# A change to a kernel

A Trainium2 kernel in raw Bass. Each change is traced through the code before it is run; then its result is given, and at the end why.

## The inputs

The reference program's inputs, by name, type and shape:

~~~text
x: float32 [4, 1024, 1024]
ctx_512: float32 [4, 1024, 256]
L0_xattn_W_k: float32 [256, 256]
L0_xattn_b_k: float32 [256]
L0_xattn_ln_gamma: float32 [1024]
L0_xattn_ln_beta: float32 [1024]
L0_ffn_gate_w: float32 [1024, 8]
L0_ffn_w1: float32 [8, 1024, 3584]
L0_ffn_w2: float32 [8, 3584, 1024]
L0_ffn_w3: float32 [8, 1024, 3584]
~~~

## The kernel

This version passes the check below. Parts that the changes do not touch are left out, as marked.

~~~python
import concourse.bass as bass
from concourse import mybir
from contextlib import ExitStack
F32 = mybir.dt.float32
F32R = mybir.dt.float32r
I32 = mybir.dt.int32
ALU = mybir.AluOpType
ACT = mybir.ActivationFunctionType
AX = mybir.AxisListType
P = 128
BATCH, SEQ, D = 4, 1024, 1024
CD = 256
E, M = 8, 3584
T = BATCH * SEQ
KT = D // P
MT = M // P
# ... lines 17 to 25 left out
KH = KT // 2
EP = 7
PAIRS = MT // 2
UNITS2 = 2 * PAIRS
PRODUCTS = UNITS2 * EP
# ... lines 31 to 54 left out
def load_first(sp, first, w1, w3, raw13, s_raw13):
    e = sp.value_load(first[0:1, 0:1], min_val=0, max_val=E - 1)
    for a, w in enumerate((w1, w3)):
        sp.dma_start(raw13[a], w[bass.ds(e, 1), :, 0:2 * P].rearrange("e (k p) m -> (e p) k m", p=P)
                     ).then_inc(s_raw13[a], 16)
def attend_and_route(nc, x, ctx_in, W_k, b_k, gamma, beta, gate_w, x1_out, x2_rows, table, meta, first_weights):
    with ExitStack() as st:
        def sb(name, shape, dt=F32):
            return st.enter_context(nc.sbuf_tensor(name, shape, dt))
        def sem(name):
            return st.enter_context(nc.semaphore(name))
# ... lines 66 to 75 left out
        before = sb("before", [P, P])
# ... lines 77 to 177 left out
        def _(sp):
# ... lines 179 to 212 left out
            with sp.Fori(0, BATCH - 1) as b:
# ... lines 214 to 220 left out
        def _(pool):
# ... lines 222 to 231 left out
            step(nc.gpsimd.memset(before[:, :], 1.0))
            step(nc.gpsimd.affine_select(out=before[:, :], in_=before[:, :], compare_op=ALU.is_gt, fill=0.0,
# ... lines 234 to 292 left out
            with pool.Fori(0, BATCH - 1) as b:
# ... lines 294 to 299 left out
        def _(pe):
            def free(n, g0):
                if not (isinstance(g0, int) and g0 + n < RING):
                    pe.wait_ge(s_ev, g0 + n - (RING - 1))
            def turn(n, g0, source):
                free(n, g0)
# ... lines 306 to 308 left out
            def stage(b, g0, n, what, t, last):
# ... lines 310 to 315 left out
                elif what == "kvT":
                    pe.wait_ge(s_ev, g0 + n)
                    for dc in range(2):
                        for jh in range(2):
                            free(n, g0)
# ... lines 321 to 336 left out
                elif what in ("outA", "outB"):
# ... lines 338 to 340 left out
                    free(n, g0)
# ... lines 342 to 368 left out
                elif what == "ranks":
                    pe.wait_ge(s_both, b + 1)
                    pe.matmul(rkp[:, :, :], before[:, :], both[:, :, :], start=True, stop=False)
# ... lines 372 to 392 left out
            with pe.Fori(0, BATCH - 1) as b:
# ... lines 394 to 396 left out
        def _(act):
# ... lines 398 to 447 left out
            with act.Fori(0, BATCH - 1) as b:
# ... lines 449 to 451 left out
        def _(dve):
# ... lines 453 to 455 left out
            def stage(step, b, what, t, turned):
                i = t % 2
                if what == "xstats":
# ... lines 459 to 464 left out
                    for r in range(UNIT):
                        done = V.bn_aggr(mv_a[:, r, :], st_a[:, r, :, :].rearrange("p a s -> p (a s)"))
                    done.then_inc(s_mva, 1)
                elif what == "norm":
# ... lines 469 to 474 left out
                    V.tensor_scalar(pn[:, i, :], xin[:, u, r, :], mv_a[:, r, 0:1], rs_a[:, r:r + 1],
                                    ALU.subtract, ALU.mult).then_inc(s_pn, 1)
# ... lines 477 to 482 left out
                elif what == "scores":
                    dve.wait_ge(s_mvs, b * BT + t + 1)
                    zt = z[:, i, :]
                    V.scalar_tensor_tensor(out=zt, in0=simp[:, i, :], scalar=mv_s[:, i, 0:1], in1=gam[:, :],
                                           op0=ALU.subtract, op1=ALU.mult).then_inc(s_z1, 1)
# ... lines 488 to 504 left out
                elif what == "x2":
# ... lines 506 to 509 left out
                    V.tensor_scalar(x2[:, i, :], x1[:, i, :], mv_b[:, i, 0:1], rs_b[:, i:i + 1],
                                    ALU.subtract, ALU.mult).then_inc(s_x2, 1)
# ... lines 512 to 515 left out
            def choices(step, b):
# ... lines 517 to 522 left out
                V.tensor_tensor(lg[:, :, :], lgp, wide(m1[:, :]), ALU.subtract).then_inc(s_lgr, 1)
# ... lines 524 to 571 left out
            with dve.Fori(0, BATCH - 1) as b:
# ... lines 573 to 576 left out
            step(V.tensor_tensor(cnt, lbase[:, :], ebase[:, :], ALU.subtract))
# ... lines 578 to 585 left out
            step(V.scalar_tensor_tensor(out=odd, in0=nsl, scalar=2.0, in1=units, op0=ALU.mult, op1=ALU.subtract))
# ... lines 587 to 596 left out
            step(V.tensor_tensor(beg, end, nsl, ALU.subtract))
# ... lines 598 to 604 left out
            step(V.tensor_tensor(t_a, s_i, by_slot(beg), ALU.subtract))
            step(V.scalar_tensor_tensor(out=t_b, in0=t_a, scalar=float(2 * HALF), in1=by_slot(odd), op0=ALU.mult,
                                        op1=ALU.subtract))
# ... lines 608 to 612 left out
            step(V.tensor_tensor(t_a, t_a, start, ALU.subtract))
# ... lines 614 to 643 left out
def ring_after(steps):
    size = {"ctxT": 4, "kvT": 4, "kv": 4, "turn1": 2, "outA": 1, "outB": 1, "turn2": 2}
    n, after = 0, {}
    for step in steps:
        n += size.get(step[0], 0)
        after[step] = n
    return n, after
# ... lines 651 to 677 left out
def experts(nc, w1, w3, w2, out, x2_rows, table, meta, raw13, s_raw13):
    with ExitStack() as st:
        def sb(name, shape, dt=F32):
            return st.enter_context(nc.sbuf_tensor(name, shape, dt))
        def sem(name):
            return st.enter_context(nc.semaphore(name))
        hd = nc.dram_tensor("hd", [2 * MT, P, COLS], F32, kind="Internal").ap()
        xh = sb("xh", [P, EP, KH, COLS], F32R)
        xl = sb("xl", [P, EP, KH, COLS], F32R)
        wh = sb("wh", [P, EP * KH * P], F32R)
        wl = sb("wl", [P, EP * KH * P], F32R)
        sums = sb("sums", [P, 4, KH, P])
# ... lines 690 to 695 left out
        id_g = sb("id_g", [P, 10, 2], I32)
# ... lines 697 to 704 left out
        flat13 = [r.rearrange("p k m -> p (k m)") for r in raw13]
# ... lines 706 to 715 left out
        steady = [sums[:, q, :, :] for q in range(4)]
        first_q = [steady, [flat_hid[:, q * HALF:(q + 1) * HALF].rearrange("p (k c) -> p k c", k=KH)
# ... lines 718 to 725 left out
        s_sum = sem("s_sum")
        s_whi = sem("s_whi")
        s_wlo = sem("s_wlo")
# ... lines 729 to 750 left out
        s_ids = sem("s_ids")
# ... lines 752 to 762 left out
        s_xlo = sem("s_xlo")
# ... lines 764 to 777 left out
        def weight_part(a, e):
            if e in SUM_OF:
                return sums[:, SUM_OF[e], :, :]
            mt, kh = {0: (0, 0), 3: (0, 1), 6: (1, 1)}[e]
            return raw13[a][:, kh * KH:(kh + 1) * KH, mt * P:(mt + 1) * P]
        def entry(w, e):
            return w[:, e * HALF:(e + 1) * HALF]
        def by_k(ap):
            return ap.rearrange("p (k c) -> p k c", k=KH)
# ... lines 787 to 790 left out
        def tail(q):
            kh, nh = q % 2, q // 2
            return tiny[:, kh * KH:(kh + 1) * KH, nh * TAIL:(nh + 1) * TAIL]
# ... lines 794 to 798 left out
        def _(sp):
            def load13(e, a, i):
                sp.dma_start(raw13[a], w13v[a][bass.ds(e, 1), :, :, bass.ds(i * (2 * P), 2 * P)].rearrange(
                    "e p k m -> (e p) k m")).then_inc(s_raw13[a], 16)
# ... lines 803 to 810 left out
            def store_hidden(s, i):
                sp.wait_ge(s_hid, s * (PAIRS * 3) + i * 3 + 3)
# ... lines 813 to 818 left out
            def loads(e, s, c, lo, hi):
                with sp.Fori(lo, hi) as i2:
                    for par in range(2):
                        step(e, s, c, i2, par)
            with sp.Fori(0, SLOTS) as s:
                with sp.If(slot_value(sp, 2, s, N8_MOST) > 0):
                    e = slot_value(sp, 0, s, E - 1)
                    e_next = slot_value(sp, 0, s + 1, E - 1)
                    with sp.Fori(0, PAIRS - 1) as i:
                        for a in range(2):
                            sp.wait_ge(s_wlo, s * PRODUCTS + i * (2 * EP) + (a + 1) * EP)
                            load13(e, a, i + 1)
                        store_hidden(s, i)
                    sp.wait_ge(s_hst, s * (PAIRS * 16) + PAIRS * 16)
                    sp.wait_ge(s_wlo, s * PRODUCTS + (PRODUCTS - EP))
                    for par in range(2):
                        load_w2(e, 0, par, par)
                    sp.wait_ge(s_wlo, s * PRODUCTS + PRODUCTS)
                    for par in range(2):
                        load_h(0, par, par)
                    store_hidden(s, PAIRS - 1)
                    loads(e, s, 0, 1, MT // 2 - 1)
                    sp.wait_ge(s_hst, s * (PAIRS * 16) + PAIRS * 16 + 16)
# ... lines 842 to 856 left out
        def _(act):
# ... lines 858 to 861 left out
            def weight_hi(s, i, a, e, fresh=False, first=False):
                if first:
                    pass
                elif fresh:
                    act.wait_ge(s_down, s * (STEPS * 4) + (4 if e == 0 else 8))
                else:
                    act.wait_ge(s_prod, s * PRODUCTS + i * (2 * EP) + a * EP + e + 1)
                if e == 0:
                    act.wait_ge(s_raw13[a], s * (PAIRS * 16) + i * 16 + 16)
                if e in SUM_OF:
                    act.wait_ge(s_sum, s * (PAIRS * 8) + i * 8 + a * 4 + SUM_OF[e] + 1)
                copy(by_k(entry(wh, e)), weight_part(a, e)).then_inc(s_whi, 1)
            def product_done(s, i, a, e):
                act.wait_ge(s_prod, s * PRODUCTS + i * (2 * EP) + a * EP + e + 1 + EP)
            def unit(s, i, a, cols, after):
                g = s * UNITS2 + i * 2 + a
                product_done(s, i, a, 0)
                act.wait_ge(s_v, g + 1)
                copy(in_sbuf(s1, cols), in_psum(b1, cols)).then_inc(s_s1, 1)
                for e in range(EP):
                    if e == 3 and a == 0:
                        product_done(s, i, a, 3)
                        act.wait_ge(s_c11, g + 1)
                        silu(in_sbuf(sil[:, 0], cols), in_psum(b1, cols)).then_inc(s_c11, 1)
                    if e == 5 and a == 0:
                        act.wait_ge(s_c22, g + 1)
                        silu(sil[:, 3, 0:cols], sil[:, 3, 0:cols]).then_inc(s_sil, 1)
                    if e == 6 and a == 0:
                        act.wait_ge(s_c12, g + 2)
                        silu(sil[:, 1, 0:cols], sil[:, 1, 0:cols]).then_inc(s_sil, 1)
                    after(e)
                if a == 0:
                    act.wait_ge(s_c21, g + 2)
                    silu(sil[:, 2, 0:cols], sil[:, 2, 0:cols]).then_inc(s_sil, 1)
            def down_free(s, t, entries):
                if t < 2:
                    act.wait_ge(s_prod, s * PRODUCTS + (UNITS2 - 1) * EP + entries + EP)
# ... lines 899 to 909 left out
            def turned_out(s, c, cols):
                for d in (0, 2):
                    act.wait_ge(s_down, s * (STEPS * 4) + 4 * (c * MT + MT - 1) + d + 1 + 8)
                    act.wait_ge(s_yt, s * 20 + 5 * c + 5)
                    if c == 0:
                        act.wait_ge(s_hid, s * (PAIRS * 3) + PAIRS * 3)
                    copy(in_sbuf(yT[:, d], cols), in_psum(pair[d], cols)).then_inc(s_yta, 1)
            def rows_quads(n, to, side, free=None):
                for q in range(4):
                    act.wait_ge(s_xt, n * 4 + q + 1)
                    if q == 0 and free is not None:
                        act.wait_ge(*free)
# ... lines 922 to 940 left out
            def down_phase(s, cols):
# ... lines 942 to 946 left out
                rows_quads(n, steady, 1, free=(s_wlo, s * PRODUCTS + PRODUCTS))
                for c in range(4):
# ... lines 949 to 954 left out
                    for i in range(3, EP):
                        steps(t + 2 * i, t + 2 * i + 2) if i > 3 else steps(t + 5, t + 8)
                        rows_hi(n + c, c, i, steady)
                    if c == 1:
                        steps(t + 14, t + 15)
                        for i in range(3):
                            tail_hi(s + 1, i)
                        steps(t + 15, t + 16)
                        for i in range(3, EP):
                            tail_hi(s + 1, i)
                        steps(t + 16, t + MT)
                    else:
                        steps(t + 14, t + MT)
                    if c < 3:
                        steps(t + MT, t + MT + 1)
                    else:
                        weight_hi(s + 1, 0, 0, 0, fresh=True)
                    turned_out(s, c, cols)
                    if c < 3:
                        rows_quads(n + c + 1, steady, 1, free=(s_xlo, (n + c + 1) * EP))
                    if c == 0:
                        tail_quads(s + 1)
                for e in range(1, EP):
                    weight_hi(s + 1, 0, 0, e, fresh=True)
            def slot(s, cols):
                with act.Fori(0, PAIRS - 1) as i:
                    silu(free_at_start[:, 15:16], free_at_start[:, 14:15])
                    unit(s, i, 0, cols, lambda e: weight_hi(s, i, 1, e))
                    unit(s, i, 1, cols, lambda e: weight_hi(s, i + 1, 0, e))
                i = PAIRS - 1
                silu(free_at_start[:, 15:16], free_at_start[:, 14:15])
                unit(s, i, 0, cols, lambda e: weight_hi(s, i, 1, e))
                def begin_down(e):
                    if e < 2:
                        w2_hi(s, e)
                    elif e in (3, 4):
                        h_hi(s, e - 3, cols)
                unit(s, i, 1, cols, begin_down)
                down_phase(s, cols)
            act.wait_ge(s_clear, 1)
            for e in range(EP):
                weight_hi(0, 0, 0, e, first=True)
            for c in range(4):
                rows_quads(c, first_q[c % 2], 1 - c % 2,
                           free=((s_wlo, EP) if c == 0 else (s_xlo, (c - 1) * EP) if c > 1 else None))
                for i in range(EP):
                    rows_hi(c, c, i, first_q[c % 2])
            act.wait_ge(s_tt, 1)
            copy(tiny[:, :, :], pair[1][:, 1, :].rearrange("p (k c) -> p k c", k=KT)).then_inc(s_tq, 1)
            for i in range(EP):
                tail_hi(0, i)
            with act.Fori(0, SLOTS) as s:
                width = slot_value(act, 2, s, N8_MOST)
                with act.If(width > 0):
                    with act.If(width > BANK // 8):
                        with act.If(width > WIDTHS[-2] // 8):
                            slot(s, WIDTHS[-1])
                        with act.Else():
                            slot(s, WIDTHS[-2])
                        act.nop()
                    with act.Else():
                        slot(s, BANK)
                    act.nop()
        @block.vector
        def _(dve):
            V = nc.vector
            def less(out, a, b):
                return V.tensor_tensor(out, a, b, ALU.subtract)
            def plus(out, a, b):
                return V.tensor_tensor(out, a, b, ALU.add)
            def weight_sum(s, i, a, n):
                A11, A12, A21, A22 = (raw13[a][:, kh * KH:(kh + 1) * KH, mt * P:(mt + 1) * P]
                                      for mt in range(2) for kh in range(2))
                done = s * (PAIRS * 8) + i * 8 + a * 4
                if n == 0:
                    dve.wait_ge(s_raw13[a], s * (PAIRS * 16) + i * 16 + 16)
                    less(sums[:, 0, :, :], A11, A21).then_inc(s_sum, 1)
                elif n == 1:
                    plus(sums[:, 1, :, :], A21, A22).then_inc(s_sum, 1)
                elif n == 2:
                    dve.wait_ge(s_sum, done + 2)
                    less(sums[:, 2, :, :], sums[:, 1, :, :], A11).then_inc(s_sum, 1)
                else:
                    dve.wait_ge(s_sum, done + 3)
                    less(sums[:, 3, :, :], A12, sums[:, 2, :, :]).then_inc(s_sum, 1)
            def row_sum(n, quads, i):
                x11, x21, x12, x22 = quads
                if i == 0:
                    dve.wait_ge(s_quad, n * 4 + 4)
                    dve.wait_ge(s_xlo, n * EP + 1)
                    less(x11, x12, x11).then_inc(s_xsum, 1)
                elif i == 1:
                    less(x12, x22, x12).then_inc(s_xsum, 1)
                elif i == 2:
                    dve.wait_ge(s_xsum, n * 4 + 1)
                    dve.wait_ge(s_xlo, n * EP + 3)
                    less(x22, x22, x11).then_inc(s_xsum, 1)
                else:
                    dve.wait_ge(s_xsum, n * 4 + 3)
                    less(x21, x21, x22).then_inc(s_xsum, 1)
            def tail_sums(s):
                x11, x21, x12, x22 = (tail(q) for q in range(4))
                dve.wait_ge(s_tq, s + 1)
                dve.wait_ge(s_tlo, s * EP + 3)
                less(x11, x12, x11).then_inc(s_tsum, 1)
                less(x12, x22, x12).then_inc(s_tsum, 1)
                dve.wait_ge(s_tsum, s * 4 + 1)
                less(x22, x22, x11).then_inc(s_tsum, 1)
                dve.wait_ge(s_tsum, s * 4 + 3)
                less(x21, x21, x22).then_inc(s_tsum, 1)
            def weight_lo(s, i, a, e):
                dve.wait_ge(s_whi, s * PRODUCTS + i * (2 * EP) + a * EP + e + 1)
# ... lines 1067 to 1073 stand in the diff
                def gate(q, n):
# ... lines 1075 to 1085 stand in the diff
                    dve.wait_ge(s_c11, g + 1)
                    dve.wait_ge(s_hst, pr * 16 + 16)
                    dve.wait_ge(s_added, s + 1)
                    V.tensor_tensor(in_sbuf(hid[:, 0], cols), in_sbuf(sil[:, 0], cols), in_psum(b1, cols), ALU.mult
                                    ).then_inc(s_c11, 1)
                after(3)
                product_done(s, i, a, 4)
                plus(in_sbuf(v, cols), in_sbuf(s1, cols), in_psum(b2, cols)).then_inc(s_v, 1)
                dve.wait_ge(s_v, g + 2)
                plus(in_sbuf(to[:, 3], cols), in_sbuf(v, cols), in_psum(b4, cols)).then_inc(s_c22, 1)
                after(4)
                if a == 1:
                    dve.wait_ge(s_c22, g + 1)
                    gate(3, 1)
                product_done(s, i, a, 5)
                plus(in_sbuf(to[:, 1], cols), in_sbuf(v, cols), in_psum(b5, cols)).then_inc(s_c12, 1)
                after(5)
                if a == 1:
                    dve.wait_ge(s_c12, g + 2)
                    gate(1, 2)
                product_done(s, i, a, 6)
                dve.wait_ge(s_u2, g + 1)
                plus(in_sbuf(to[:, 2], cols), in_sbuf(u2, cols), in_psum(b4, cols)).then_inc(s_c21, 1)
                after(6)
                if a == 1:
                    dve.wait_ge(s_c21, g + 2)
                    gate(2, 3)
            def w2_lo(s, t):
                par, at = t % 2, t // (3 * MT)
                dve.wait_ge(s_w2hi, s * STEPS + t + 1)
                less(down_w(wl, par), raw2[at][par], down_w(wh, par).bitcast(F32)).then_inc(s_w2lo, 1)
            def h_lo(s, t, cols):
                par, at = t % 2, t // (3 * MT)
                dve.wait_ge(s_hhi, s * STEPS + t + 1)
                less(down_h(wl, par)[:, 0:cols], rawh[at][par][:, 0:cols], down_h(wh, par)[:, 0:cols].bitcast(F32)
                     ).then_inc(s_hlo, 1)
            def turned_out(s, c, cols):
                for d in (1, 3):
                    dve.wait_ge(s_down, s * (STEPS * 4) + 4 * (c * MT + MT - 1) + d + 1 + 8)
                    dve.wait_ge(s_yt, s * 20 + 5 * c + 5)
                    V.tensor_copy(in_sbuf(yT[:, d], cols), in_psum(pair[d], cols)).then_inc(s_ytd, 1)
            def rows_out(s, c, cols):
                nh = c // 2
                dve.wait_ge(s_wt, s + 1)
                if c > 0:
                    dve.wait_ge(s_sc, s * 320 + 80 * c)
                else:
                    dve.wait_ge(s_hst, s * (PAIRS * 16) + PAIRS * 16 + 16)
                for j in range(5 if cols > BANK else 4):
                    dve.wait_ge(s_yt, s * 20 + 5 * c + j + 1 + 5)
                    p = TAIL if j == 4 else P
                    from_ = pair[0][0:p, 1, :] if j == 4 else pair[j][:, 0, :]
                    V.tensor_scalar((ys + [ys_tail[c]])[j][0:p, :], from_, wt_s[0:p, j * 2 + nh:j * 2 + nh + 1], None, ALU.mult
                                    ).then_inc(s_ys, 2 if j == 3 and cols <= BANK else 1)
            def rows_lo(n, c, i, quads):
                e, q, _ = X_PARTS[i]
                dve.wait_ge(s_xhi, n * EP + i + 1)
                cs = slice(c * P, (c + 1) * P)
                less(xl[:, e, :, cs], quads[q], xh[:, e, :, cs].bitcast(F32)).then_inc(s_xlo, 1)
            def tail_lo(s, i):
                e, q, _ = X_PARTS[i]
                dve.wait_ge(s_thi, s * EP + i + 1)
                cs = slice(4 * P, 4 * P + TAIL)
                less(xl[:, e, :, cs], tail(q), xh[:, e, :, cs].bitcast(F32)).then_inc(s_tlo, 1)
            def down_phase(s, cols):
                def steps(lo, hi):
                    for t in range(lo, hi):
                        w2_lo(s, t)
                        h_lo(s, t, cols)
                n = s * 4 + 4
                for c in range(4):
                    t = c * MT
                    steps(t + (2 if c == 0 else 1), t + 4)
                    rows_lo(n + c, c, 0, steady)
                    rows_lo(n + c, c, 1, steady)
                    row_sum(n + c, steady, 0)
                    steps(t + 4, t + 5)
                    rows_lo(n + c, c, 2, steady)
                    steps(t + 5, t + 6)
                    for i in range(1, 4):
                        row_sum(n + c, steady, i)
                        steps(t + 5 + i, t + 6 + i) if i < 3 else None
                    rows_lo(n + c, c, 3, steady)
                    for i in range(4, EP):
                        steps(t + 2 * i, t + 2 * i + 2)
                        rows_lo(n + c, c, i, steady)
                    if c == 1:
                        steps(t + 14, t + 15)
                        for i in range(3):
                            tail_lo(s + 1, i)
                        tail_sums(s + 1)
                        steps(t + 15, t + 16)
                        for i in range(3, EP):
                            tail_lo(s + 1, i)
                        steps(t + 16, t + MT)
                    elif c < 3:
                        steps(t + 14, t + MT)
                    else:
                        steps(t + 14, t + 20)
                        for k in range(4):
                            steps(t + 20 + 2 * k, t + 22 + 2 * k)
                            weight_sum(s + 1, 0, 0, k)
                    if c < 3:
                        steps(t + MT, t + MT + 1)
                    else:
                        weight_lo(s + 1, 0, 0, 0)
                    turned_out(s, c, cols)
                    if c == 3:
                        for e in (1, 2):
                            weight_lo(s + 1, 0, 0, e)
                    rows_out(s, c, cols)
                for e in range(3, EP):
# ... lines 1198 to 1213 stand in the diff
            for i, free in enumerate((s_w2lo, s_hlo)):
                V.memset(free_at_start[:, 4 + i:5 + i], 0.0).then_inc(free, 2)
            V.memset(free_at_start[:, 6:7], 0.0).then_inc(s_ys, 5)
            V.memset(free_at_start[:, 7:8], 0.0).then_inc(s_hst, 16)
            V.memset(flat_sil[:, 2 * D:], 0.0)
            V.memset(flat_hid[:, 2 * D:], 0.0)
            V.memset(free_at_start[:, 14:15], 0.0).then_inc(s_clear, 1)
            A11, A12, A21, A22 = (raw13[0][:, kh * KH:(kh + 1) * KH, mt * P:(mt + 1) * P]
                                  for mt in range(2) for kh in range(2))
            dve.wait_ge(s_raw13[0], 16)
            less(sums[:, 0, :, :], A11, A21).then_inc(s_sum, 1)
            plus(sums[:, 1, :, :], A21, A22).then_inc(s_sum, 1)
            dve.wait_ge(s_sum, 2)
            less(sums[:, 2, :, :], sums[:, 1, :, :], A11).then_inc(s_sum, 1)
            dve.wait_ge(s_sum, 3)
            less(sums[:, 3, :, :], A12, sums[:, 2, :, :]).then_inc(s_sum, 1)
            for e in range(EP):
                weight_lo(0, 0, 0, e)
            for c in range(4):
                for i in range(3):
                    rows_lo(c, c, i, first_q[c % 2])
                for i in range(4):
                    row_sum(c, first_q[c % 2], i)
                for i in range(3, EP):
                    rows_lo(c, c, i, first_q[c % 2])
            for i in range(3):
                tail_lo(0, i)
            tail_sums(0)
            for i in range(3, EP):
                tail_lo(0, i)
            with dve.Fori(0, SLOTS) as s:
                width = slot_value(dve, 2, s, N8_MOST)
                with dve.If(width > 0):
                    with dve.If(width > BANK // 8):
                        with dve.If(width > WIDTHS[-2] // 8):
                            slot(s, WIDTHS[-1])
                        with dve.Else():
                            slot(s, WIDTHS[-2])
                        dve.nop()
                    with dve.Else():
                        slot(s, BANK)
                    dve.nop()
        @block.tensor
        def _(pe):
            def parts_of(n):
                return [(0, 0, n)] if n <= BANK else [(0, 0, n // 2), (1, n // 2, n)]
            def unit(s, u, n):
                g = s * UNITS2 + u
                base = s * PRODUCTS + u * EP
                def product(e, to, begin):
                    pe.wait_ge(s_wlo, base + e + 1)
                    for k in range(KH):
                        ks = slice(k * P, (k + 1) * P)
                        for i, (w, x) in enumerate(((wh, xh), (wh, xl), (wl, xh))):
                            for c, lo, hi in parts_of(n):
                                mm = pe.matmul(to[:, c, 0:hi - lo], entry(w, e)[:, ks], x[:, e, k, lo:hi],
                                               start=begin and k == 0 and i == 0, stop=k == KH - 1 and i == 2,
                                               skip_group_check=True)
                    mm.then_inc(s_prod, 1)
                pe.wait_ge(s_xlo, s * (4 * EP) + 4 * EP)
                pe.wait_ge(s_tlo, s * EP + EP)
                pe.wait_ge(s_ys, s * 20 + 5)
                pe.wait_ge(s_c11, g + 1)
                product(0, b1, True)
                pe.wait_ge(s_c21, g + 1)
                product(1, b4, True)
                pe.wait_ge(s_v, g + 1)
                product(2, b2, True)
                pe.wait_ge(s_s1, g + 1)
                product(3, b1, False)
                pe.wait_ge(s_u2, g + 1)
                product(4, b2, False)
                pe.wait_ge(s_c12, g + 1)
                product(5, b5, True)
                pe.wait_ge(s_c22, g + 1)
                product(6, b4, False)
# ... lines 1290 to 1331 left out
            def turn_rows(xs, side, ready, gathered, count):
                for q in range(4):
                    kh, nh = q % 2, q // 2
# ... lines 1335 to 1337 left out
                    for k in range(KH):
                        at = (kh * KH + k) * P
# ... lines 1340 to 1350 left out
                def turn(j, steps):
                    r = TAIL if j == 4 else P
                    for d in range(4):
                        o = pair[0][0:r, 1, d * P:(d + 1) * P] if j == 4 else pair[j][:, 0, d * P:(d + 1) * P]
                        mm = pe.transpose(o, yT[:, d, j * P:j * P + r], ident[:, :])
                    mm.then_inc(s_yt, steps)
                pe.wait_ge(s_yta, s * 8 + c * 2 + 2)
                pe.wait_ge(s_ytd, s * 8 + c * 2 + 2)
                for j in range(3):
                    turn(j, 1)
                with pe.If(width > BANK // 8):
                    turn(3, 1)
                    turn(4, 1)
                with pe.Else():
                    turn(3, 2)
                pe.nop()
            def slot(s, width):
                with pe.Fori(0, UNITS2) as u:
                    by_width(width, lambda n: unit(s, u, n))
                def read(q):
                    if q == 0:
                        pe.wait_ge(s_c11, s * UNITS2 + UNITS2 + 1)
                        pe.wait_ge(s_c12, s * UNITS2 + UNITS2 + 1)
                        pe.wait_ge(s_c21, s * UNITS2 + UNITS2 + 1)
                turn_rows(xg, 1, read, s_xg, s * 128 + 32)
                with pe.Fori(0, 4) as c:
                    with pe.Fori(0, MT // 2) as i2:
                        by_width(width, lambda n: down(s, c, i2, n))
                    with pe.If(c < 3):
                        def evicted(q):
                            pe.wait_ge((s_yta, s_ytd)[q % 2], s * 8 + c * 2 + q // 2 + 1)
                            pe.wait_ge(s_quad, s * 16 + c * 4 + 16 + q + 1)
                            if q == 3:
                                pe.wait_ge(s_quad, s * 16 + c * 4 + 20 + 1)
                        turn_rows(xg, 1, evicted, s_xg, s * 128 + c * 32 + 64)
                    pe.nop()
                    with pe.If(c == 0):
                        turn_tail(s * 16 + 22, s_xgt, s * 16 + 16)
                    pe.nop()
                    turn_back(s, c, width)
                    with pe.If(c == 0):
                        pe.wait_ge(s_tq, s + 2)
                        pe.nop()
                    pe.nop()
            pe.wait_ge(s_ident, 2)
            for i in range(8):
                for j in range(4):
                    mm = pe.transpose(pair[i // 2][:, i % 2, j * P:(j + 1) * P], ident[:, :], ident[:, :])
                if i == 0:
                    mm.then_inc(s_prod, EP)
                elif i == 1:
                    mm.then_inc(s_down, 8)
                elif i == 2:
                    mm.then_inc(s_yt, 5)
            for c in range(4):
                def ready(q, c=c):
                    if c > 1:
                        pe.wait_ge(s_quad, (c - 2) * 4 + q + 1)
                turn_rows(first_x[c % 2], 1 - c % 2, ready, s_xfirst[c], 32)
            turn_tail(12, s_xfirst[4], 16)
            with pe.Fori(0, SLOTS) as s:
                width = slot_value(pe, 2, s, N8_MOST)
                with pe.If(width > 0):
                    slot(s, width)
                pe.nop()
        @block.gpsimd
        def _(pool):
            G = nc.gpsimd
# ... lines 1419 to 1443 stand in the diff
                               table[bass.ds(place, 8 * P), :].rearrange("(j p h) c -> p j h c", p=P, h=2)
                               ).then_inc(s_ids, 16)
                tails = table[bass.ds(place + 8 * P, 2 * TAIL), :]
                pool.dma_start(id_g[0:TAIL, 8:10, :], tails.rearrange("(p h) c -> p h c", h=2)).then_inc(s_ids, 16)
                for h in range(2):
                    pool.dma_start(id_t[h * TAIL:(h + 1) * TAIL, :], tails.rearrange("(p h) c -> h p c", h=2)[h]
                                   ).then_inc(s_ids, 16)
            def gather(c, xs, done):
                for h in range(2):
                    pool.indirect_dma_start(out=xs[h], out_offset=None, in_=x2_rows,
                                            in_offset=bass.IndirectOffsetOnAxis(ap=id_g[:, 2 * c + h, 0:1], axis=0)
                                            ).then_inc(done, 16)
            def gather_tail(done):
                pool.indirect_dma_start(out=xg_t, out_offset=None, in_=x2_rows,
                                        in_offset=bass.IndirectOffsetOnAxis(ap=id_t[:, 0:1], axis=0)
                                        ).then_inc(done, 16)
            def scatter(s, c, width, ticked):
                nh, dh = c // 2, c % 2
                pool.wait_ge(s_ys, s * 20 + c * 5 + 10)
                tick(ticked)
                def add(j, rows):
                    p = TAIL if j == 4 else P
                    pool.indirect_dma_start(
                        out=out_halves, out_offset=bass.IndirectOffsetOnAxis(ap=rows[0:p], axis=0),
                        in_=(ys + [ys_tail[c]])[j][0:p, :], in_offset=None, compute_op=ALU.add, bounds_check=2 * T - 1,
                        oob_is_err=False).then_inc(s_sc, 16)
                def row(j):
                    return id_s[:, dh, 2 * j + nh:2 * j + nh + 1]
                add(0, row(0))
                add(1, row(1))
                with pool.If(width > 4 * P // 16):
                    add(2, row(2))
                    add(3, row(3))
                with pool.Else():
                    add(2, nowhere[:, 0:1])
                    add(3, nowhere[:, 0:1])
                with pool.If(width > BANK // 8):
                    add(4, row(4))
                with pool.Else():
# ... lines 1483 to 1491 stand in the diff
                pool.wait_ge(s_idp, s * 3 + 1)
                tick(s * 11 + 5)
                for dh in range(2):
                    G.tensor_scalar(id_s[:, dh, :], id_f[:, :], 2.0, float(dh), ALU.mult, ALU.add).then_inc(s_idp, 1)
                pool.wait_ge(s_wt, s + 1)
                pool.wait_ge(s_idp, s * 3 + 3)
                records(s + 1)
                pool.wait_ge(s_ids, s * 64 + 128)
                pool.wait_ge(s_wlo, s * PRODUCTS + (PRODUCTS - EP))
                tick(s * 11 + 6)
                gather(0, xg, s_xg)
                pool.wait_ge(s_c12, s * UNITS2 + UNITS2 + 1)
                pool.wait_ge(s_c21, s * UNITS2 + UNITS2 + 1)
                tick(s * 11 + 7)
                gather_tail(s_xgt)
                for c in range(4):
                    if c < 3:
                        pool.wait_ge(s_xt, s * 16 + 16 + 4 * c + 4)
                        tick(s * 11 + (8, 9, 11)[c])
                        gather(c + 1, xg, s_xg)
# ... lines 1512 to 1518 stand in the diff
            G.memset(ticks[:, :], 0.0).then_inc(s_tick, 1)
            G.iota(nowhere[:, :], [[0, 2]], base=2 * T, channel_multiplier=0).then_inc(s_added, 1)
            pool.wait_ge(s_idz, 1)
            records(0)
            G.memset(ident[:, :], 1.0).then_inc(s_ident, 1)
            pool.wait_ge(s_ident, 1)
            G.affine_select(out=ident[:, :], in_=ident[:, :], compare_op=ALU.is_equal, fill=0.0,
                            base=0, pattern=[[1, P]], channel_multiplier=-1).then_inc(s_ident, 1)
            pool.wait_ge(s_ids, 64)
            tick(0)
            for c in range(2):
                gather(c, first_x[c], s_xfirst[c])
            for c in range(2):
                pool.wait_ge(s_xt, 4 * c + 4)
                tick(c + 1)
                gather(c + 2, first_x[c], s_xfirst[c + 2])
# ... lines 1535 to 1542 stand in the diff
                    slot(s, width)
                pool.nop()
def moe_kernel(nc, x, ctx_in, W_k, b_k, gamma, beta, gate_w, w1, w2, w3, out):
    x2_rows = nc.dram_tensor("x2_rows", [T + 1, D], F32, kind="Internal").ap()
    table = nc.dram_tensor("table", [TAB, 2], I32, kind="Internal").ap()
    with ExitStack() as st:
        meta = st.enter_context(nc.sbuf_tensor("meta", [1, 4, META], I32))
        raw13 = [st.enter_context(nc.sbuf_tensor(f"raw13_{a}", [P, KT, 2 * P], F32))[:, :, :] for a in range(2)]
        s_raw13 = [st.enter_context(nc.semaphore(f"s_raw13_{a}")) for a in range(2)]
        attend_and_route(nc, x, ctx_in, W_k, b_k, gamma, beta, gate_w, out, x2_rows, table, meta,
                         lambda sp, first: load_first(sp, first, w1, w3, raw13, s_raw13))
        experts(nc, w1, w3, w2, out, x2_rows, table, meta, raw13, s_raw13)
_INS = ['x', 'ctx_512', 'L0_xattn_W_k', 'L0_xattn_b_k', 'L0_xattn_ln_gamma', 'L0_xattn_ln_beta', 'L0_ffn_gate_w',
        'L0_ffn_w1', 'L0_ffn_w2', 'L0_ffn_w3']
def kernel(**inputs):
    import numpy as _np
    import concourse.bacc as _bacc
    from concourse.bass_utils import run_bass_kernel_spmd as _run
    nc = _bacc.Bacc("TRN2", target_bir_lowering=False, num_devices=1)
    arrays, args = {}, []
    for name in _INS:
        a = _np.ascontiguousarray(inputs[name])
        arrays[f"in_{name}"] = a
        args.append(nc.dram_tensor(f"in_{name}", a.shape, mybir.dt.from_np(a.dtype), kind="ExternalInput").ap())
    args.append(nc.dram_tensor("out_x", (BATCH, SEQ, D), F32, kind="ExternalOutput").ap())
    moe_kernel(nc, *args)
    r = _run(nc, [arrays], core_ids=[0])
    return r.results[0]["out_x"]
~~~

## The check

Each version is built for the chip and then run in the instruction-level simulator with its race detector on. The run must end, and the outputs must be finite and agree with the reference within bounds. A version can fail by a data race, a semaphore race, a deadlock, NaN or inf, wrong values, a read of memory that it has not written, or a refusal by the build. The simulator fills memory that was never written with NaN and refuses most reads of bytes that still belong to an earlier tile. The race detector takes semaphore waits and drains, with what follows from them, as order. Queue order serves between TensorE's matmuls and transposes, except in the row-tile case below; on another engine it does not order a compute instruction's write after an earlier compute instruction's read, whatever the distance. It also counts as data races, when nothing orders them, two engines on one PSUM bank and 32-partition quadrant, reads included; two matmuls from different row tiles of one tiling mode into one bank and quadrant; and two Pool instructions in which different Q7 cores both read or both write the same 16 partitions, the cores being counted from each operand's start partition. A wait on an engine's compute instruction covers its earlier compute instructions. Most reads of SBUF or PSUM bytes last written under another tensor's name are refused, padding included.

## Change 1, to the kernel above

~~~diff
--- before.py
+++ after.py
@@ -1067,7 +1067,7 @@
                 less(by_k(entry(wl, e)), weight_part(a, e), by_k(entry(wh, e)).bitcast(F32)).then_inc(s_wlo, 1)
             def product_done(s, i, a, e):
                 dve.wait_ge(s_prod, s * PRODUCTS + i * (2 * EP) + a * EP + e + 1 + EP)
-            def unit(s, i, a, cols, after):
+            def unit(s, i, a, cols, after, following):
                 g = s * UNITS2 + i * 2 + a
                 pr = s * PAIRS + i
                 to = (sil, hid)[a]
@@ -1075,11 +1075,15 @@
                     dve.wait_ge(s_sil, pr * 3 + n)
                     V.tensor_tensor(hid[:, q, 0:cols], sil[:, q, 0:cols], hid[:, q, 0:cols], ALU.mult
                                     ).then_inc(s_hid, 1)
+                following(0)
                 after(0)
+                following(1)
                 after(1)
+                following(2)
                 product_done(s, i, a, 2)
                 dve.wait_ge(s_s1, g + 1)
                 plus(in_sbuf(u2, cols), in_sbuf(s1, cols), in_psum(b2, cols)).then_inc(s_u2, 1)
+                following(3)
                 after(2)
                 if a == 1:
                     product_done(s, i, a, 3)
@@ -1198,16 +1202,16 @@
                     weight_lo(s + 1, 0, 0, e)
             def slot(s, cols):
                 with dve.Fori(0, PAIRS - 1) as i:
-                    unit(s, i, 0, cols, lambda e: weight_lo(s, i, 1, e))
-                    unit(s, i, 1, cols, lambda e: weight_lo(s, i + 1, 0, e))
+                    unit(s, i, 0, cols, lambda e: weight_lo(s, i, 1, e), lambda n: weight_sum(s, i, 1, n))
+                    unit(s, i, 1, cols, lambda e: weight_lo(s, i + 1, 0, e), lambda n: weight_sum(s, i + 1, 0, n))
                 i = PAIRS - 1
-                unit(s, i, 0, cols, lambda e: weight_lo(s, i, 1, e))
+                unit(s, i, 0, cols, lambda e: weight_lo(s, i, 1, e), lambda n: weight_sum(s, i, 1, n))
                 def begin_down(e):
                     if e < 2:
                         w2_lo(s, e)
                     elif e in (3, 4):
                         h_lo(s, e - 3, cols)
-                unit(s, i, 1, cols, begin_down)
+                unit(s, i, 1, cols, begin_down, lambda n: None)
                 down_phase(s, cols)
             for i, free in enumerate((s_c11, s_v, s_c12, s_c21)):
                 V.memset(free_at_start[:, i:i + 1], 0.0).then_inc(free, 1)
@@ -1419,25 +1423,6 @@
             def tick(n):
                 pool.wait_ge(s_tick, n + 1)
                 G.tensor_tensor(ticks[:, 0:1], ticks[:, 0:1], ticks[:, 1:2], ALU.add).then_inc(s_tick, 1)
-            def weight_sums(s, i, a, fresh=False):
-                A11, A12, A21, A22 = (raw13[a][:, kh * KH:(kh + 1) * KH, mt * P:(mt + 1) * P]
-                                      for mt in range(2) for kh in range(2))
-                before = s * PRODUCTS + i * (2 * EP) + a * EP - EP
-                done = s * (PAIRS * 8) + i * 8 + a * 4
-                pool.wait_ge(s_raw13[a], s * (PAIRS * 16) + i * 16 + 16)
-                def free(e):
-                    if not fresh:
-                        pool.wait_ge(s_wlo, before + e + 1)
-                free(1)
-                G.tensor_tensor(sums[:, 0, :, :], A11, A21, ALU.subtract).then_inc(s_sum, 1)
-                free(4)
-                G.tensor_tensor(sums[:, 1, :, :], A21, A22, ALU.add).then_inc(s_sum, 1)
-                pool.wait_ge(s_sum, done + 2)
-                free(2)
-                G.tensor_tensor(sums[:, 2, :, :], sums[:, 1, :, :], A11, ALU.subtract).then_inc(s_sum, 1)
-                pool.wait_ge(s_sum, done + 3)
-                free(5)
-                G.tensor_tensor(sums[:, 3, :, :], A12, sums[:, 2, :, :], ALU.subtract).then_inc(s_sum, 1)
             def records(s):
                 place = slot_value(pool, 1, s, E * LIST - 8 * P)
                 pool.dma_start(id_g[:, 0:8, :].rearrange("p (j h) c -> p j h c", h=2),
@@ -1483,9 +1468,7 @@
                     add(4, nowhere[:, 0:1])
                 pool.nop()
             def slot(s, width):
-                with pool.Fori(0, PAIRS - 1) as i:
-                    weight_sums(s, i + 1, 0)
-                    weight_sums(s, i + 1, 1)
+                pool.wait_ge(s_wlo, s * PRODUCTS + EP)
                 tick(s * 11 + 4)
                 G.tensor_copy(wt_s[:, :], id_g[:, :, 1].bitcast(F32)).then_inc(s_wt, 1)
                 G.tensor_copy(id_f[:, :], id_g[:, :, 0]).then_inc(s_idp, 1)
@@ -1512,7 +1495,6 @@
                     if c > 0:
                         scatter(s, c - 1, width, s * 11 + (10, 12, 13)[c - 1])
                 scatter(s, 3, width, s * 11 + 14)
-                weight_sums(s + 1, 0, 1)
                 pool.wait_ge(s_sc, s * 320 + 320)
                 G.tensor_tensor(ticks[:, 2:3], ticks[:, 2:3], ticks[:, 1:2], ALU.add).then_inc(s_added, 1)
             G.iota(id_g[:, :, :], [[0, 10], [0, 2]], base=2 * T, channel_multiplier=0).then_inc(s_idz, 1)
@@ -1535,8 +1517,6 @@
             pool.wait_ge(s_xt, 12)
             tick(3)
             gather_tail(s_xfirst[4])
-            pool.wait_ge(s_xlo, 4 * EP)
-            weight_sums(0, 0, 1)
             with pool.Fori(0, SLOTS) as s:
                 width = slot_value(pool, 2, s, N8_MOST)
                 with pool.If(width > 0):
~~~

### Trace

**1. The diff, hunk by hunk.**
- DVE `unit` gains a parameter `following`.
- `following(0)` to `following(3)` are placed around `after(0)`, `after(1)` and `after(2)`. They write `sums[:, 0..3]`, read `raw13[a]` and increment `s_sum`.
- DVE `slot` passes `weight_sum(s, i, 1, n)` in `unit(i, 0)`, `weight_sum(s, i + 1, 0, n)` in `unit(i, 1)`, and a no-op in the last unit.
- Pool `weight_sums` is removed, with its waits on `s_raw13`, `s_wlo` (the `free(e)` calls) and `s_sum`.
- The Pool `slot` loop is replaced by `pool.wait_ge(s_wlo, s * PRODUCTS + EP)`.
- `weight_sums(s + 1, 0, 1)` at the end of the Pool slot is removed.
- The Pool wait `s_xlo >= 4 * EP` and `weight_sums(0, 0, 1)` before the slots are removed.

**2. Counts of `s_sum`.** MT = 28, PAIRS = 14, PRODUCTS = 28 * 7 = 196. The DVE start adds 4 for (0,0,0). `unit(0,0)` takes it to 8 with (0,0,1), and `unit(0,1)` to 12 with (0,1,0). `unit(13,0)` reaches 13*8+8 = 112 = PAIRS*8. The down phase then does (s+1,0,0), and `unit(0,0)` of the next slot does (s+1,0,1). The formula `s*112 + i*8 + a*4` holds, with DVE now the only incrementer.

**3. Does the order inside a unit deadlock?** The `SUM_OF` table is left out, but the removed `free(1)`, `free(4)`, `free(2)`, `free(5)` show that slots 0, 1, 2, 3 belong to e = 1, 4, 2, 5. `weight_lo(1)` needs ACT's copy 1, hence sum 0, issued in `following(0)`. `weight_lo(2)` needs sum 2, from `following(2)`. Entries 4 and 5 come after `following(3)`. SP's load of `raw13[0]` for i+1 needs `s_wlo` of (i,0), produced in the unit before. No cycle appears.

**4. Is a raw13 load able to overwrite what a sum reads?** `load13(e, a, i + 1)` waits for `s_wlo` through product 7 of (i,a). Each such `weight_lo(6)` is issued after all four sums of (i,a), and a wait on it covers earlier DVE instructions. This closes inside the pair loop.

**5. Legality.** All operands of `weight_sum` are F32 SBUF slices starting at partition 0, the same instructions DVE already ran for (0,0,0). No allocation grows.

**6. Write after read on `sums`, now that reader and writer share DVE.** The reader is `weight_lo`, through `weight_part`. ACT's read is covered, since `weight_lo(e)` first waits for `s_whi`. DVE queue order does not order a write after a read under this check. The removed `free(e)` waits gave that order; `weight_sum(n=0)` waits only on `s_raw13[a]`, and n=1 on nothing.

**7. Middle trip, `unit(i,1)` into `unit(i+1,0)`.** `sums[0]` was read in `after(1)`. Later the unit does `dve.wait_ge(s_v, g + 2)`; with one start increment and one per unit, that is this unit's own `plus(v)`, issued after `after(3)`. So the read by e=1 is covered. e=4 is covered by `dve.wait_ge(s_c12, g + 2)`, whose producer follows `after(4)`. n=2 and n=3 wait on `s_sum`, which covers everything before sum 1 (and then sum 2).

**8. `unit(i,0)` into `unit(i,1)`, where the a == 1 waits are absent.** e=1 is covered by `s_v`, g+2. e=4 is read in `after(4)`; ACT's copy 6 follows `act.wait_ge(s_c12, g + 2)`, and DVE's `weight_lo(6)` waits for that copy. `sums[1]` is therefore free before `following(1)`. Both pair-loop edges are ordered by transitive waits.

**9. First slot.** `weight_lo(0,0,0,e)` is followed by `row_sum` waits on `s_xsum` up to c = 3, which cover those reads and the c = 2 use of `steady`, also `sums`. `weight_sum(0,0,1,0)` is ordered.

**10. Slot boundary.** At the end of `down_phase(s)`, c = 3, DVE issues `weight_lo(s+1,0,0,0)`, `turned_out`, `weight_lo` 1 and 2, `rows_out(s, 3, cols)`, then `weight_lo` 3 to 6. Next comes `unit(s+1,0,0)`, whose first instruction is now `following(0)`: `less(sums[:, 0, :, :], A11, A21)`. Is the read of `sums[0]` by `weight_lo(s+1,0,0,1)` known complete?
- `rows_out` waits `s_sc >= s*320 + 240`, from scatters up to c = 2 that depend on earlier `s_ys` increments.
- It waits `s_yt`, from PE turns that need `s_ytd`, incremented by `turned_out` before `weight_lo(1)`.
- `weight_lo(3..6)` wait on `s_whi`. ACT's fresh copies wait on `s_down`, `s_raw13[0]` and `s_sum`, all produced by work before `weight_lo(1)`.
- No a == 1 wait and no `s_v` wait stands here.

**11. Does the `s_raw13[1]` wait close it?** `weight_sum(s+1,0,1,0)` waits `s_raw13[1] >= (s+1)*224 + 16`. The SP lines issuing that load, 842 to 856, are left out. The printed `at = t // (3 * MT)` moves the down buffers to another place for c = 3, and `weight_sum(s+1,0,0,k)` runs in the middle of c = 3. This suggests that raw13 is reloaded around then, before `weight_lo(s+1,0,0,1)`. Nothing printed makes that load wait for `s_wlo` of the new slot. The removed Pool copy had exactly that wait, `before + 2` = (s+1)*196 + 2. The VectorE page of the Trainium skill also warns that the pipeline drain between its instructions is no data fence. The pair read by `weight_lo(1)`, written by `weight_sum(0)`, stays unordered on the printed lines.

**12. `sums[1]` at the same place.** `weight_lo(4)` reads it at the end of the down phase and `following(1)` writes it after `after(0)`. That `weight_lo(s+1,0,1,0)` waits for ACT's copy, which waits `s_prod` for the previous contents of entry 0; PE product 0 needs only `s_wlo` base+1. Full cover of entry 4 is not visible here either.

**13. Pool's replaced wait.** For s ≥ 1, `s_wlo >= s*196 + 7` follows `rows_out(s-1,3)`, so rewriting `wt_s` is safe. For s = 0 it is met by the start-up `weight_lo` calls, before any `rows_lo`. `records(1)` may then write `id_g` and `id_t` while the c = 3 gather and `gather_tail(s_xfirst[4])` are still unfinished; the removed `s_xlo >= 28` and later `s_wlo` waits ordered them. Whether Pool's wait on `s_wt` covers the gathers' index reads is not settled by the printed lines, so this is a second, weaker suspicion of the same kind.

**14. Weighing.** Counts, legality, deadlock and the inner loop close. The slot boundary loses the `free(1)` order and nothing printed replaces it; the start-up index buffers are a possible second case. The forecast is a data race on `sums` between `weight_lo` and `weight_sum`, both on DVE, with the unseen SP load as the main doubt.

Verdict before the run: it fails with a data race (chance of passing: 27 in 100).

### Result

The version failed with a data race.

~~~text
RaceCondition: Single-core race (core 0)
WRITE(id_g) without proper synchronization with prior op READ(id_g) that updates s_xfirst3 to 16, but this WRITE only waited on s_xfirst3 >= 0. The current op is SDMA packets on SWDGE queue 0 (qPoolDynamic) engines 0,1,2,3,4,5,6,7,8,9,10,11,12,13,14,15 (#95 on engine 0).
Prior Instruction I-14861 :  PL DMACopy out=[dt.float32@sil_set:[[2176, 128], [1, 1024]]] in=[dt.float32@x2_rows_set:[[1024, 4097], [1, 1024]], dt.int32@id_g_set+12:[[20, 128], [1, 1]], R[Pool_last_index_14859]] queue=qPoolDynamic mode=Copy oob_is_err=True cce_op=AluOpType.bypass single_packet=False ant_dge_precooked=False  update:S[s_xfirst3]+=16
Current Instruction I-14942 :  PL DMACopy out=[dt.int32@id_g_set:[[20, 128], [4, 4], [1, 4]], R64[Pool_bcreg0_lo:Pool_bcreg0_hi]] in=[dt.int32@table_set:R[Pool_tmp_14940][[4, 128], [512, 4], [1, 4]], R64[Pool_bcreg0_lo:Pool_bcreg0_hi]] queue=qPoolDynamic mode=Copy oob_is_err=True cce_op=AluOpType.bypass single_packet=False ant_dge_precooked=False  update:S[s_ids]+=16
~~~

## Trying a fix

Step 13 found this fault: `records(1)` rewrites `id_g` while the c = 3 start-up gather, counted by `s_xfirst3`, may still read it. A repair must supply the start-up `rows_lo` and `tail_lo` as order. Step 10's unordered `sums` reads at the slot boundary are mended too.

~~~diff
--- before.py
+++ after.py
@@ -1202,4 +1202,5 @@
                     weight_lo(s + 1, 0, 0, e)
             def slot(s, cols):
+                dve.wait_ge(s_wlo, s * PRODUCTS + EP)
                 with dve.Fori(0, PAIRS - 1) as i:
                     unit(s, i, 0, cols, lambda e: weight_lo(s, i, 1, e), lambda n: weight_sum(s, i, 1, n))
@@ -1469,5 +1470,5 @@
                 pool.nop()
             def slot(s, width):
-                pool.wait_ge(s_wlo, s * PRODUCTS + EP)
+                pool.wait_ge(s_wlo, s * PRODUCTS + EP + 1)
                 tick(s * 11 + 4)
                 G.tensor_copy(wt_s[:, :], id_g[:, :, 1].bitcast(F32)).then_inc(s_wt, 1)
~~~

Count 8 of `s_wlo` comes from `weight_lo(0, 0, 1, 0)`, issued after every start-up `rows_lo` and `tail_lo`, so both index buffers are free. It needs nothing from Pool's current slot, so no deadlock is expected. The DVE wait covers all seven entries read before `following(0)` and `following(1)`. An alias or an order formerly carried by Pool's `s_sum`, in lines left out, remains the main risk; a pass is likely. Chance of passing: 83 in 100.

The patched version passed the check.

The run confirms that count 8 ends the reported race; nothing was run on a chip. The patch cures it and gives up no part of the change, though count 7 served later slots. The DVE wait was not tested alone; it asks for all seven entries, while `sums` holds four. "A repair must supply the start-up `rows_lo` and `tail_lo`" is too strong: waits on `s_xfirst[3]` and `s_xfirst[4]` would also do. The try's "both index buffers are free" rests partly on lines left out: those that lead from the gathers through `turn_rows`, `turn_tail` and ACT's copies to `rows_lo` and `tail_lo`.

## Why change 1 failed

A write by one DMA to an index tile that an earlier gather reads, as to `id_g` here, is not ordered by the queue they share; a wait that follows the gather's completion count orders it. This is the check's rule, and the DMA page of the Trainium skill agrees.

Before the change, `s_xlo` >= 28 and the pair loop's `s_wlo` waits protected the index buffers. The replacement, count 7 of `s_wlo`, is met at s = 0 by `weight_lo` calls that stand before every `rows_lo`, so it does not follow the c = 3 gather. The eighth `weight_lo` again stands behind the start-up loops. Harm on a chip is not established.

The trace in hindsight. The trace foresaw the kind of failure, but step 14 put `sums` first, while the message names `id_g`. Step 13 had the reported pair but left it open.

Step 13 is false in "not settled by the printed lines": `s_wt` is incremented by Pool's own `tensor_copy`, whereas the gather signals `s_xfirst[3]`, and Pool's start-up `s_xt` waits stop at 12, short of chunk 3.

Step 14 is wrong to rank the index buffers as only "a possible second case": theirs is the reported race.

Step 11 rests on left-out SP lines and a guess about the reload. Step 12 argues from printed lines, but "needs only `s_wlo` base+1" is false: PE also waits on `s_xlo`, `s_tlo`, `s_ys` and `s_c11` before product 0, though none of these follows `weight_lo(4)`.

The runs do not settle the `sums` race: the first stopped at its first error, and the patched version already has a wait there. That wait, `dve.wait_ge(s_wlo, s * PRODUCTS + EP)`, closes the slot boundary in any case; inside the pair loop the transitive waits of steps 7 and 8 serve.

To carry over. When a block of work moves off an engine, list what its waits ordered for later instructions there, and test the replacement wait at the first trip: a count met by increments that do not follow a DMA's completion does not order a later write after that DMA's reads.
